# A change to a kernel

A Trainium2 kernel in raw Bass. Each change is traced through the code before it is run; then its result is given, and at the end why.

## The inputs

The reference program's inputs, by name, type and shape:

~~~text
x: float32 [4, 1024, 256]
ctx_768: float32 [4, 77, 192]
L0_xattn_Wq: float32 [256, 512]
L0_xattn_Wk: float32 [192, 512]
L0_xattn_Wv: float32 [192, 512]
L0_xattn_Wo: float32 [512, 256]
L0_xattn_bo: float32 [256]
L0_ffn_gate_w: float32 [256, 8]
L0_ffn_w1: float32 [8, 256, 1024]
L0_ffn_b1: float32 [8, 1024]
L0_ffn_w2: float32 [8, 1024, 256]
L0_ffn_b2: float32 [8, 256]
L1_xattn_Wq: float32 [256, 1024]
L1_xattn_Wk: float32 [192, 1024]
L1_xattn_Wv: float32 [192, 1024]
L1_xattn_Wo: float32 [1024, 256]
L1_xattn_bo: float32 [256]
L1_ffn_Wg: float32 [256, 16]
L1_ffn_bg: float32 [16]
L1_ffn_w1: float32 [16, 256, 256]
L1_ffn_b1: float32 [16, 1]
L1_ffn_w2: float32 [16, 256, 256]
L1_ffn_b2: float32 [16, 1]
L1_ffn_w3: float32 [16, 256, 256]
L1_ffn_b3: float32 [16, 1]
~~~

## The kernel

This version passes the check below. Parts that the changes do not touch are left out, as marked.

~~~python
from contextlib import ExitStack
import concourse.bass as bass
from concourse import mybir
F32 = mybir.dt.float32
F32R = mybir.dt.float32r
U32 = mybir.dt.uint32
ALU = mybir.AluOpType
ACT = mybir.ActivationFunctionType
AX_X = mybir.AxisListType.X
P = 128
B, S, D = 4, 1024, 256
KD = D // P
NT = S // P
NC, DC = 77, 192
CH = DC // 2
DH = 64
GH = 8
GP = GH // 2
GW = GH * NC
HALF = GW // 2
NCH = -(-GW // P)
PW = NCH * P
E0, F0, TOPK0 = 8, 1024, 2
FT = F0 // P
CHK = 512
NCK = S // CHK
TPC = CHK // P
E1, K1 = 16, 64
EPS = 1e-5
LOWEST = -3.0e38
class Program:
    def __init__(self, nc, ctx):
        self.nc, self.ctx = nc, ctx
        self.bank = [ctx.enter_context(nc.psum_tensor(f"bank{i}", [P, 512], F32)) for i in range(8)]
        self.x = self.sb("x_res", [P, B * NT, D])
        self.mean = self.sb("mean", [P, B * NT])
        self.rstd = self.sb("rstd", [P, B * NT])
        self.ident = self.sb("ident", [P, P])
        self.route_w = self.sb("route_w", [P, B, TOPK0])
        self.route_i = self.sb("route_i", [P, B, 8], U32)
        self.ffn_bias = self.sb("ffn_bias", [P, B, D])
        self.carry = self.sb("wait_carry", [P, 256])
        self.carries = 0
        self.one = self.sb("one", [P, 1])
    def wait_apart(self, engine, sem, value):
        engine.wait_ge(sem, value)
        spare = self.carry[:, self.carries:self.carries + 1]
        if engine is self.nc.vector:
            engine.memset(spare, 0.0)
        else:
            engine.tensor_tensor(spare, self.one[:], self.one[:], ALU.mult)
        self.carries += 1
    def sb(self, name, shape, dt=F32):
        return self.ctx.enter_context(self.nc.sbuf_tensor(name, shape, dt))
    def sem(self, name):
        return self.ctx.enter_context(self.nc.semaphore(name))
def load_phase(pr, x_in, ident_in):
    nc = pr.nc
    with ExitStack() as ctx:
        stats = ctx.enter_context(nc.sbuf_tensor("ld_stats", [P, B, NT, 6], F32))
        mv = ctx.enter_context(nc.sbuf_tensor("ld_mv", [P, B, NT, 2], F32))
        ve = ctx.enter_context(nc.sbuf_tensor("ld_ve", [P, B, NT], F32))
        power = ctx.enter_context(nc.sbuf_tensor("ld_power", [P, NT], F32))
        batch_in = [pr.sem(f"ld_batch_in{b}") for b in range(B)]
        ident_ready = pr.sem("ld_ident_in")
        stats_done = pr.sem("ld_stats_done")
        mv_done = pr.sem("ld_mv_done")
        ve_done = pr.sem("ld_ve_done")
        power_set = pr.sem("ld_power_set")
        block = ctx.enter_context(nc.Block())
        @block.sync
        def _(sp):
            for b in range(B):
                sp.dma_start(pr.x[:, bass.ts(b, NT), :],
                             x_in[b].rearrange("(t p) d -> p t d", p=P)).then_inc(batch_in[b], 16)
            sp.dma_start(pr.ident[:], ident_in).then_inc(ident_ready, 16)
            sp.wait_ge(ident_ready, 16)
        @block.vector
        def _(dve):
            for b in range(B):
                dve.wait_ge(batch_in[b], 16)
                for t in range(NT):
                    dve.bn_stats(stats[:, b, t, :], pr.x[:, b * NT + t, :]).then_inc(stats_done, 1)
                for t in range(NT):
                    dve.wait_ge(stats_done, b * NT + t + 1)
                    dve.bn_aggr(mv[:, b, t, :], stats[:, b, t, :]).then_inc(mv_done, 1)
                dve.wait_ge(mv_done, b * NT + NT)
                dve.tensor_copy(pr.mean[:, bass.ts(b, NT)], mv[:, b, :, 0])
                dve.tensor_scalar(ve[:, b, :], mv[:, b, :, 1], EPS, None, ALU.add).then_inc(ve_done, 1)
        @block.gpsimd
        def _(pool):
            pool.memset(pr.one[:], 1.0)
            pool.memset(power[:], -0.5).then_inc(power_set, 1)
            pool.wait_ge(power_set, 1)
            for b in range(B):
                pool.wait_ge(ve_done, b + 1)
                pool.tensor_tensor(pr.rstd[:, bass.ts(b, NT)], ve[:, b, :], power[:], ALU.pow)
        @block.scalar
        def _(act):
            pass
        @block.tensor
        def _(pe):
            pass
def attention_phase(pr, name, heads, ctxT_in, wqT_in, wk_in, wv_in, wo_in, bo_in):
    nc = pr.nc
    groups = heads // GH
    pairs = heads // 2
    bodies = B * groups // 2
    UB = 2 * NT
    PREPS = NT * (2 // groups)
    AHEAD = 2
    LAG_T, LAG_AV, LAG_RES, LAG_ST, LAG_AG, LAG_FIN = 2, 3, 4, 5, 7, 8
    STEPS = UB + LAG_FIN + 1
    n = name
    def place(it, k):
        shift, kk = divmod(k, UB)
        p, t = divmod(kk, NT)
        return ((it + shift) * 2 + p if groups == 1 else it + shift), p, t
    def prep_due(k):
        return groups == 1 or k % UB < NT
    def prep_count(it, k):
        return it * PREPS + (k if groups == 1 else k // UB * NT + k % UB)
    with ExitStack() as ctx:
        def sb(nm, shape, dt=F32):
            return ctx.enter_context(nc.sbuf_tensor(f"{n}.{nm}", shape, dt))
        def sem(nm):
            return pr.sem(f"{n}_{nm}")
        kT = sb("kT", [P, pairs, B * NC])
        vT = sb("vT", [P, pairs, B * NC])
        wqT = sb("wqT", [P, pairs, D])
        wo = sb("wo", [P, pairs, D])
        bo = sb("bo", [P, D])
        vdiag = sb("vdiag", [P, GP * (PW + 2 * NC)])
        kb = sb("kb", [P, GP, NC])
        g_hi = sb("g_hi", [P, 2, KD, GW], F32R)
        g_lo = sb("g_lo", [P, 2, KD, GW], F32R)
        v_hi = sb("v_hi", [P, 2, NCH, D], F32R)
        v_lo = sb("v_lo", [P, 2, NCH, D], F32R)
        xT_hi = sb("xT_hi", [P, KD, S], F32R)
        xT_lo = sb("xT_lo", [P, KD, S], F32R)
        ER = 4
        ex = sb("ex", [P, ER, PW])
        pT = sb("pT", [P, 2, PW])
        pT_hi = sb("pT_hi", [P, 2, PW], F32R)
        pT_lo = sb("pT_lo", [P, 2, PW], F32R)
        xn = sb("xn", [P, 2, D])
        mx = sb("mx", [P, 2, GH])
        sm = sb("sm", [P, 2, GH])
        rc = sb("rc", [P, 2, GH])
        stats = sb("stats", [P, NT, 6])
        mv = sb("mv", [P, 2, NT, 2])
        ve = sb("ve", [P, 2, NT])
        power = sb("power", [P, NT])
        wk = sb("wk", [CH, 2, heads * DH])
        wv = sb("wv", [CH, 2, heads * DH])
        cT = sb("ctxT", [CH, 2, B * NC])
        proj_in, weights_in = sem("proj_in"), sem("weights_in")
        proj_done, proj_copied = sem("proj_done"), sem("proj_copied")
        zeroed, power_set = sem("zeroed"), sem("power_set")
        misc_written, misc_hi, misc_free = sem("misc_written"), sem("misc_hi"), sem("misc_free")
        vdiag_ready = sem("vdiag_ready")
        xn_ready, bo_added = sem("xn_ready"), sem("bo_added")
        sc_done, max_done, sub_done = sem("scores_done"), sem("max_done"), sem("sub_done")
        exp_done, sum_done, rec_done, mul_done = sem("exp_done"), sem("sum_done"), sem("rec_done"), sem("mul_done")
        tr_done, pT_copied, pT_lo_done = sem("probsT_done"), sem("pT_copied"), sem("pT_lo_done")
        av_done, res_done = sem("av_done"), sem("res_done")
        ve_done = sem("ve_done")
        score_bank = [[pr.bank[0], pr.bank[1]], [pr.bank[2], pr.bank[3]]]
        probT_bank = [pr.bank[4], pr.bank[5]]
        av_bank, misc_bank = pr.bank[6], pr.bank[7]
        CPB = 4
        V_USES = [(c, min(2, NCH - c)) for c in range(0, NCH, 2)]
        SETUP = 2 * KD + len(V_USES)
        assert SETUP <= NT
        def uses_of_step(it, k, last):
            uses = []
            if prep_due(k + AHEAD) and not (last and k + AHEAD >= UB):
                uses.append(("prep", k + AHEAD))
            if k % NT < SETUP and not (last and k >= NT):
                uses.append(("setup", k // NT + 1, k % NT))
            return uses
        FIRST_USES = [("setup", 0, j) for j in range(SETUP)] + [("prep", k) for k in range(AHEAD)]
        PER_BODY = PREPS + 2 * SETUP
        def numbered(it, last):
            at, out = len(FIRST_USES) + it * PER_BODY, []
            for k in range(UB):
                now = []
                for use in uses_of_step(it, k, last):
                    now.append((at, use))
                    at = at + 1
                out.append(now)
            return out
        def bodies_of(engine, body):
            body(0, first=True, last=bodies == 1)
            if bodies > 3:
                with engine.Fori(1, bodies - 1) as it:
                    body(it, first=False, last=False)
            elif bodies == 3:
                body(1, first=False, last=False)
            if bodies > 1:
                body(bodies - 1, first=False, last=True)
        def vdiag_rows(lo, off):
            v = vdiag[lo:lo + DH, :].rearrange("p (g z) -> p g z", g=GP)
            return v[:, :, off:off + NC]
        def misc_heads():
            return misc_bank[:, 0:HALF].rearrange("p (h j) -> p h j", h=GP)
        def heads_of(g, p, kd, odd):
            return g[:, p, kd, :].rearrange("p (h o j) -> p h o j", o=2, j=NC)[:, :, odd, :]
        def pass_of(it, q):
            b, p, _ = place(it, q * NT)
            return b, p, (0 if groups == 1 else p)
        block = ctx.enter_context(nc.Block())
        @block.sync
        def _(sp):
            for dst, src, done in ((cT[:], ctxT_in.rearrange("(c p) n -> p c n", p=CH), proj_in),
                                   (wk[:], wk_in.rearrange("(c p) n -> p c n", p=CH), proj_in),
                                   (wv[:], wv_in.rearrange("(c p) n -> p c n", p=CH), proj_in),
                                   (wqT[:], wqT_in.rearrange("(c p) n -> p c n", p=P), weights_in),
                                   (wo[:], wo_in.rearrange("(c p) n -> p c n", p=P), weights_in),
                                   (bo[:], bo_in.to_broadcast([P, D]), weights_in)):
                sp.dma_start(dst, src).then_inc(done, 16)
            sp.wait_ge(proj_in, 48)
            sp.wait_ge(weights_in, 48)
        @block.tensor
        def _(pe):
            pe.wait_ge(proj_in, 48)
            for j in range(2 * pairs):
                if j >= 4:
                    pe.wait_ge(proj_copied, j - 3)
                w = (wk if j < pairs else wv)[:, :, bass.ts(j % pairs, P)]
                for c in range(2):
                    mm = pe.matmul(pr.bank[j % 4][:, 0:B * NC], w[:, c, :], cT[:, c, :], start=(c == 0), stop=(c == 1))
                mm.then_inc(proj_done, 1)
            pe.wait_ge(proj_copied, 2 * pairs)
            pe.wait_ge(weights_in, 48)
            def setup(it, q, j):
                b, p, g = pass_of(it, q)
                if j < 2 * KD:
                    odd, kd = divmod(j, KD)
                    lo = DH * odd
                    for pair in range(GP):
                        mm = pe.matmul(misc_bank[:, bass.ts(pair, NC)], wqT[lo:lo + DH, g * GP + pair, bass.ts(kd, P)],
                                       kb[lo:lo + DH, pair, :], start=True, stop=True)
                else:
                    c0, m = V_USES[j - 2 * KD]
                    for c in range(c0, c0 + m):
                        inside = [h for h in range(GP) if h * 2 * NC < (c + 1) * P and (h + 1) * 2 * NC > c * P]
                        for h in inside:
                            mm = pe.matmul(misc_bank[:, bass.ts(c - c0, D)], vdiag[:, h * PW + c * P:h * PW + c * P + P],
                                           wo[:, g * GP + h, :], start=(h == inside[0]), stop=(h == inside[-1]))
                return mm
            def prep(it, k):
                for kd in range(KD):
                    mm = pe.transpose(misc_bank[:, bass.ts(kd, P)], xn[:, k % 2, bass.ts(kd, P)], pr.ident[:])
                return mm
            def misc(it, at, use):
                if use[0] == "prep":
                    pe.wait_ge(xn_ready, prep_count(it, use[1]) + 1)
                elif use[2] == 0:
                    pe.wait_ge(vdiag_ready, it * 2 + use[1] + 1)
                pe.wait_ge(misc_free, at + 1)
                (prep(it, use[1]) if use[0] == "prep" else setup(it, use[1], use[2])).then_inc(misc_written, 1)
            def scores(it, k, ready):
                u = it * UB + k
                _, p, t = place(it, k)
                pe.wait_ge(sub_done, u + 1)
                pe.wait_ge(misc_free, ready + 1)
                for half in range(2):
                    i = 0
                    for kd in range(KD):
                        for xt, gm in ((xT_hi, g_hi), (xT_lo, g_hi), (xT_hi, g_lo)):
                            mm = pe.matmul(score_bank[k % 2][half][:, 0:HALF], xt[:, kd, bass.ts(t, P)],
                                           gm[:, p, kd, bass.ts(half, HALF)], start=(i == 0), stop=(i == 3 * KD - 1))
                            i += 1
                mm.then_inc(sc_done, 1)
            def probs_transpose(it, k):
                u = it * UB + k
                pe.wait_ge(mul_done, u + 1)
                pe.wait_ge(pT_copied, u + 1)
                for c in range(NCH):
                    bk = probT_bank[c // CPB]
                    mm = pe.transpose(bk[:, bass.ts(c % CPB, P)], ex[:, k % ER, bass.ts(c, P)], pr.ident[:])
                mm.then_inc(tr_done, 1)
            def attend(it, k):
                u = it * UB + k
                _, p, _ = place(it, k)
                pe.wait_ge(pT_lo_done, u + 1)
                pe.wait_ge(res_done, u + 1)
                i = 0
                for c in range(NCH):
                    for pt, vm in ((pT_hi, v_hi), (pT_lo, v_hi), (pT_hi, v_lo)):
                        mm = pe.matmul(av_bank[:, 0:D], pt[:, k % 2, bass.ts(c, P)], vm[:, p, c, :],
                                       start=(i == 0), stop=(i == 3 * NCH - 1))
                        i += 1
                mm.then_inc(av_done, 1)
            for at, use in enumerate(FIRST_USES):
                misc(0, at, use)
            def body(it, first, last):
                uses = numbered(it, last)
                done = len(FIRST_USES) + it * PER_BODY
                for k in range(STEPS if last else UB):
                    if k < UB:
                        for at, use in uses[k][:1]:
                            misc(it, at, use)
                        scores(it, k, done)
                        for at, use in uses[k][1:]:
                            misc(it, at, use)
                        done = done + len(uses[k])
                    if (k >= LAG_T or not first) and k < UB + LAG_T:
                        probs_transpose(it, k - LAG_T)
                    if (k >= LAG_AV or not first) and k < UB + LAG_AV:
                        attend(it, k - LAG_AV)
            bodies_of(pe, body)
        @block.scalar
        def _(act):
            for j in range(2 * pairs):
                act.wait_ge(proj_done, j + 1)
                dst = (kT if j < pairs else vT)[:, j % pairs, :]
                act.activation(dst, pr.bank[j % 4][:, 0:B * NC], ACT.Copy).then_inc(proj_copied, 1)
            def misc(it, at, use):
                act.wait_ge(misc_written, at + 1)
                if use[0] == "prep":
                    t = use[1] % NT
                    ins = act.activation(xT_hi[:, :, bass.ts(t, P)], misc_bank[:, 0:D].rearrange("p (c t) -> p c t", c=KD),
                                         ACT.Copy)
                else:
                    _, p, _ = pass_of(it, use[1])
                    j = use[2]
                    if j < 2 * KD:
                        ins = act.activation(heads_of(g_hi, p, j % KD, j // KD), misc_heads(), ACT.Copy,
                                             scale=float(DH) ** -0.5)
                    else:
                        c0, m = V_USES[j - 2 * KD]
                        ins = act.activation(v_hi[:, p, c0:c0 + m, :].rearrange("p c d -> p (c d)"),
                                             misc_bank[:, 0:m * D], ACT.Copy)
                ins.then_inc(misc_hi, 1)
            def exp(it, k):
                u = it * UB + k
                act.wait_ge(sub_done, u + 3)
                act.activation(ex[:, k % ER, 0:GW], ex[:, k % ER, 0:GW], ACT.Exp).then_inc(exp_done, 1)
            def probT_copy(it, k):
                u = it * UB + k
                act.wait_ge(tr_done, u + 1 + ER)
                act.wait_ge(av_done, u + 1)
                for dst in (pT_hi, pT):
                    act.activation(dst[:, k % 2, 0:CPB * P], probT_bank[0][:], ACT.Copy)
                    ins = act.activation(dst[:, k % 2, CPB * P:PW], probT_bank[1][:, 0:PW - CPB * P], ACT.Copy)
                ins.then_inc(pT_copied, 1)
            act.wait_ge(zeroed, 2)
            for at, use in enumerate(FIRST_USES):
                misc(0, at, use)
            def body(it, first, last):
                uses = numbered(it, last)
                for k in range(UB + LAG_T if last else UB):
                    if k < UB:
                        for at, use in uses[k]:
                            misc(it, at, use)
                    if k >= LAG_T or not first:
                        probT_copy(it, k - LAG_T)
                    if k < UB:
                        exp(it, k)
            bodies_of(act, body)
        @block.vector
        def _(dve):
            dve.memset(vdiag[:], 0.0).then_inc(zeroed, 1)
            dve.memset(ex[:, :, GW:PW], 0.0).then_inc(zeroed, 1)
            dve.sem_inc(sub_done, 2)
            dve.sem_inc(tr_done, ER)
            dve.sem_inc(av_done, 2)
            dve.sem_inc(pT_copied, 1)
            dve.sem_inc(res_done, 1)
            dve.sem_inc(misc_free, 1)
            dve.wait_ge(zeroed, 2)
            dve.wait_ge(proj_copied, 2 * pairs)
            def place_kv(it, q, at):
                b, _, g = pass_of(it, q)
                pr.wait_apart(dve, misc_free, at + 1)
                for odd in range(2):
                    lo = DH * odd
                    dve.tensor_copy(vdiag_rows(lo, NC * odd), vT[lo:lo + DH, g * GP:(g + 1) * GP, bass.ts(b, NC)])
                dve.tensor_copy(kb[:], kT[:, g * GP:(g + 1) * GP, bass.ts(b, NC)]).then_inc(vdiag_ready, 1)
            def misc(it, at, use):
                if use[0] == "prep":
                    cols = bass.ts(use[1] % NT, P)
                    dve.wait_ge(misc_hi, at + 1)
                    ins = dve.tensor_tensor(xT_lo[:, :, cols], misc_bank[:, 0:D].rearrange("p (c t) -> p c t", c=KD),
                                            xT_hi[:, :, cols].bitcast(F32), ALU.subtract)
                else:
                    _, p, _ = pass_of(it, use[1])
                    j = use[2]
                    if j == 0:
                        place_kv(it, use[1], at)
                    dve.wait_ge(misc_hi, at + 1)
                    if j < 2 * KD:
                        ins = dve.scalar_tensor_tensor(out=heads_of(g_lo, p, j % KD, j // KD), in0=misc_heads(),
                                                       scalar=float(DH) ** -0.5,
                                                       in1=heads_of(g_hi, p, j % KD, j // KD).bitcast(F32),
                                                       op0=ALU.mult, op1=ALU.subtract)
                    else:
                        c0, m = V_USES[j - 2 * KD]
                        ins = dve.tensor_tensor(v_lo[:, p, c0:c0 + m, :].rearrange("p c d -> p (c d)"),
                                                misc_bank[:, 0:m * D],
                                                v_hi[:, p, c0:c0 + m, :].bitcast(F32).rearrange("p c d -> p (c d)"),
                                                ALU.subtract)
                ins.then_inc(misc_free, 1)
            def normalise(it, k, at):
                b, _, t = place(it, k)
                dve.wait_ge(misc_written, at)
                dve.tensor_scalar(xn[:, k % 2, :], pr.x[:, b * NT + t, :], pr.mean[:, bass.ds(b * NT + t, 1)],
                                  pr.rstd[:, bass.ds(b * NT + t, 1)], ALU.subtract, ALU.mult).then_inc(xn_ready, 1)
            def score_max(it, k):
                u = it * UB + k
                dve.wait_ge(sc_done, u + 1)
                for half in range(2):
                    rd = dve.tensor_reduce(mx[:, k % 2, bass.ts(half, GH // 2)],
                                           score_bank[k % 2][half][:, 0:HALF].rearrange("p (h j) -> p h j", h=GH // 2),
                                           AX_X, ALU.max)
                rd.then_inc(max_done, 1)
            def score_sub(it, k):
                u = it * UB + k
                dve.wait_ge(max_done, u + 1)
                dve.wait_ge(tr_done, u + 1)
                for half in range(2):
                    m = mx[:, k % 2, bass.ts(half, GH // 2)].unsqueeze(2).to_broadcast([P, GH // 2, NC])
                    ss = dve.tensor_tensor(ex[:, k % ER, bass.ts(half, HALF)].rearrange("p (h j) -> p h j", h=GH // 2),
                                           score_bank[k % 2][half][:, 0:HALF].rearrange("p (h j) -> p h j", h=GH // 2),
                                           m, ALU.subtract)
                ss.then_inc(sub_done, 1)
            def exp_sum(it, k):
                u = it * UB + k
                dve.wait_ge(exp_done, u + 1)
                dve.tensor_reduce(sm[:, k % 2, :], ex[:, k % ER, 0:GW].rearrange("p (h j) -> p h j", h=GH),
                                  AX_X, ALU.add).then_inc(sum_done, 1)
            def exp_rec(it, k):
                u = it * UB + k
                dve.wait_ge(sum_done, u + 1)
                dve.reciprocal(rc[:, k % 2, :], sm[:, k % 2, :]).then_inc(rec_done, 1)
            def residual(it, k):
                u = it * UB + k
                b, _, t = place(it, k)
                dve.wait_ge(av_done, u + 3)
                if prep_due(k):
                    dve.wait_ge(bo_added, prep_count(it, k) + 1)
                xt = pr.x[:, b * NT + t, :]
                dve.tensor_tensor(xt, xt, av_bank[:, 0:D], ALU.add).then_inc(res_done, 1)
            def finishes(k):
                return groups == 1 or k % UB >= NT
            def tile_stats(it, k):
                b, _, t = place(it, k)
                dve.bn_stats(stats[:, t, :], pr.x[:, b * NT + t, :])
            def tile_mean(it, k):
                _, p, t = place(it, k)
                dve.bn_aggr(mv[:, p, t, :], stats[:, t, :])
            def batch_mean(it, k):
                b, p, _ = place(it, k)
                dve.tensor_copy(pr.mean[:, bass.ts(b, NT)], mv[:, p, :, 0])
                dve.tensor_scalar(ve[:, p, :], mv[:, p, :, 1], EPS, None, ALU.add).then_inc(ve_done, 1)
            for at, use in enumerate(FIRST_USES):
                if use[0] == "prep":
                    normalise(0, use[1], at)
                misc(0, at, use)
            normalise(0, AHEAD, len(FIRST_USES) - 1)
            def body(it, first, last):
                uses = numbered(it, last)
                done = len(FIRST_USES) + it * PER_BODY
                for k in range(STEPS if last else UB):
                    if (k >= 1 or not first) and k <= UB:
                        exp_sum(it, k - 1)
                    if (k >= LAG_RES or not first) and k < UB + LAG_RES:
                        residual(it, k - LAG_RES)
                    if (k >= 1 or not first) and k <= UB:
                        exp_rec(it, k - 1)
                    if (k >= LAG_ST or not first) and finishes(k - LAG_ST) and k < UB + LAG_ST:
                        if k >= UB + LAG_RES:
                            pr.wait_apart(dve, res_done, it * UB + k - LAG_ST + 2)
                        tile_stats(it, k - LAG_ST)
                    if (k >= LAG_AG or not first) and finishes(k - LAG_AG) and k < UB + LAG_AG:
                        if k >= UB + LAG_RES:
                            dve.drain()
                        tile_mean(it, k - LAG_AG)
                    if (k >= LAG_FIN or not first) and finishes(k - LAG_FIN) and (k - LAG_FIN) % NT == NT - 1:
                        if k >= UB + LAG_RES:
                            dve.drain()
                        batch_mean(it, k - LAG_FIN)
                    if k < UB:
                        for at, use in uses[k][:1]:
                            misc(it, at, use)
                        if prep_due(k + AHEAD + 1) and not (last and k + AHEAD + 1 >= UB):
                            normalise(it, k + AHEAD + 1, done + 1)
                        score_max(it, k)
                        for at, use in uses[k][1:]:
                            misc(it, at, use)
                        score_sub(it, k)
                        done = done + len(uses[k])
            bodies_of(dve, body)
        @block.gpsimd
        def _(pool):
            pool.memset(power[:], -0.5).then_inc(power_set, 1)
            pool.wait_ge(power_set, 1)
            pool.wait_ge(weights_in, 48)
            def normalise_probs(it, k):
                u = it * UB + k
                pool.wait_ge(rec_done, u + 1)
                e3 = ex[:, k % ER, 0:GW].rearrange("p (h j) -> p h j", h=GH)
                pool.tensor_tensor(e3, e3, rc[:, k % 2, :].unsqueeze(2).to_broadcast([P, GH, NC]),
                                   ALU.mult).then_inc(mul_done, 1)
            def probT_lo(it, k):
                u = it * UB + k
                pool.wait_ge(pT_copied, u + 2)
                pool.tensor_tensor(pT_lo[:, k % 2, :], pT[:, k % 2, :], pT_hi[:, k % 2, :].bitcast(F32),
                                   ALU.subtract).then_inc(pT_lo_done, 1)
            def add_bo(it, k):
                b, _, t = place(it, k)
                pr.wait_apart(pool, xn_ready, prep_count(it, k) + 1)
                xt = pr.x[:, b * NT + t, :]
                pool.tensor_tensor(xt, xt, bo[:], ALU.add).then_inc(bo_added, 1)
            def rstd(it, k):
                b, p, _ = place(it, k)
                count = it * (2 // groups) + (k // NT if groups == 1 else k // UB) + 1
                pr.wait_apart(pool, ve_done, count)
                pool.tensor_tensor(pr.rstd[:, bass.ts(b, NT)], ve[:, p, :], power[:], ALU.pow)
            for k in range(AHEAD):
                add_bo(0, k)
            def body(it, first, last):
                for k in range(STEPS if last else UB):
                    if (k >= 1 or not first) and k <= UB:
                        normalise_probs(it, k - 1)
                    if (k >= LAG_T or not first) and k < UB + LAG_T:
                        probT_lo(it, k - LAG_T)
                    if k < UB and prep_due(k + AHEAD) and not (last and k + AHEAD >= UB):
                        add_bo(it, k + AHEAD)
                    if (k >= LAG_FIN or not first) and (groups == 1 or (k - LAG_FIN) % UB >= NT) and (k - LAG_FIN) % NT == NT - 1:
                        rstd(it, k - LAG_FIN)
            bodies_of(pool, body)
def router_phase(pr, gate_in, b2_in, iota_in):
    nc = pr.nc
    with ExitStack() as ctx:
        def sb(nm, shape, dt=F32):
            return ctx.enter_context(nc.sbuf_tensor(f"rt.{nm}", shape, dt))
        def sem(nm):
            return pr.sem(f"rt_{nm}")
        XR = 4
        STEPS = 8 + 4 * B
        xn = sb("xn", [P, XR, D])
        ones = sb("ones", [P, 1])
        gate = sb("gate", [P, KD, E0])
        b2 = sb("b2", [E0, D])
        iota = sb("iota", [P, E0])
        meanT = sb("meanT", [P, B, KD, P])
        top = sb("top", [P, B, 8])
        neg = sb("neg", [P, B])
        ez = sb("ez", [P, B, E0])
        tot = sb("tot", [P, B])
        rtot = sb("rtot", [P, B])
        probs = sb("probs", [P, B, E0])
        topi = sb("topi", [P, B, 8])
        pair = sb("pair", [P, B])
        rpair = sb("rpair", [P, B])
        hit = sb("hit", [P, B, TOPK0, E0])
        comb = sb("comb", [P, B, E0])
        combT = sb("combT", [E0, B, P])
        const_in, ones_set = sem("const_in"), sem("ones_set")
        xn_ready, summed = sem("xn_ready"), sem("summed")
        mean_copied, logits_done = sem("mean_copied"), sem("logits_done")
        step, exp_done = sem("step"), sem("exp_done")
        combT_done, combT_copied, bias_done = sem("combT_done"), sem("combT_copied"), sem("bias_done")
        mean_bank, logit_bank, comb_bank = pr.bank[0], pr.bank[1], pr.bank[2]
        bias_bank = [pr.bank[3], pr.bank[4]]
        block = ctx.enter_context(nc.Block())
        @block.sync
        def _(sp):
            sp.dma_start(gate[:], gate_in.rearrange("(c p) e -> p c e", p=P)).then_inc(const_in, 16)
            sp.dma_start(b2[:], b2_in).then_inc(const_in, 16)
            sp.dma_start(iota[:], iota_in).then_inc(const_in, 16)
            sp.wait_ge(const_in, 48)
        @block.tensor
        def _(pe):
            pe.wait_ge(ones_set, 1)
            for b in range(B):
                for t in range(NT):
                    i = b * NT + t
                    pe.wait_ge(xn_ready, i + 1)
                    for kd in range(KD):
                        mm = pe.matmul(mean_bank[:, b * KD + kd:b * KD + kd + 1], xn[:, i % XR, bass.ts(kd, P)], ones[:],
                                       start=(i == 0 and kd == 0), stop=(t == NT - 1), skip_group_check=True)
                    mm.then_inc(summed, 1)
            pe.wait_ge(mean_copied, 1)
            pe.wait_ge(const_in, 48)
            for b in range(B):
                for kd in range(KD):
                    mm = pe.matmul(logit_bank[:, bass.ts(b, E0)], meanT[:, b, kd, :], gate[:, kd, :],
                                   start=(kd == 0), stop=(kd == KD - 1))
            mm.then_inc(logits_done, 1)
            pe.wait_ge(step, STEPS)
            for b in range(B):
                mm = pe.transpose(comb_bank[0:E0, bass.ts(b, P)], comb[:, b, :], pr.ident[:])
            mm.then_inc(combT_done, 1)
            pe.wait_ge(combT_copied, 1)
            for b in range(B):
                mm = pe.matmul(bias_bank[b // 2][:, bass.ts(b % 2, D)], combT[:, b, :], b2[:], start=True, stop=True)
            mm.then_inc(bias_done, 1)
        @block.vector
        def _(dve):
            dve.memset(ones[:], 1.0).then_inc(ones_set, 1)
            for i in range(B * NT):
                if i >= XR:
                    dve.wait_ge(summed, i - XR + 1)
                dve.tensor_scalar(xn[:, i % XR, :], pr.x[:, i, :], pr.mean[:, i:i + 1], pr.rstd[:, i:i + 1],
                                  ALU.subtract, ALU.mult).then_inc(xn_ready, 1)
            dve.wait_ge(summed, B * NT)
            dve.tensor_scalar(meanT[:].rearrange("p b k m -> p (b k) m"),
                              mean_bank[:, 0:B * KD].unsqueeze(2).to_broadcast([P, B * KD, P]), 1.0 / S, None,
                              ALU.mult).then_inc(mean_copied, 1)
            dve.wait_ge(logits_done, 1)
            lg = logit_bank[:, 0:B * E0].rearrange("p (b e) -> p b e", b=B)
            count = [0]
            def then(ins):
                count[0] += 1
                ins.then_inc(step, 1)
                dve.wait_ge(step, count[0])
            def each(n):
                return n.unsqueeze(2).to_broadcast([P, B, E0])
            then(dve.tensor_reduce(neg[:], lg, AX_X, ALU.max))
            then(dve.tensor_tensor(ez[:], lg, each(neg[:]), ALU.subtract))
            dve.wait_ge(exp_done, 1)
            then(dve.tensor_reduce(tot[:], ez[:], AX_X, ALU.add))
            then(dve.reciprocal(rtot[:], tot[:]))
            then(dve.tensor_tensor(probs[:], ez[:], each(rtot[:]), ALU.mult))
            for b in range(B):
                then(dve.max(top[:, b, :], probs[:, b, :]))
                then(dve.max_index(pr.route_i[:, b, :], top[:, b, :], probs[:, b, :]))
            then(dve.tensor_copy(topi[:], pr.route_i[:]))
            then(dve.tensor_tensor(pair[:], top[:, :, 0], top[:, :, 1], ALU.add))
            then(dve.reciprocal(rpair[:], pair[:]))
            dve.tensor_tensor(pr.route_w[:], top[:, :, 0:TOPK0], rpair[:].unsqueeze(2).to_broadcast([P, B, TOPK0]),
                              ALU.mult).then_inc(bias_done, 2)
            dve.wait_ge(bias_done, 2)
            for b in range(B):
                dve.tensor_scalar(hit[:, b, 0, :], iota[:], topi[:, b, 0:1], pr.route_w[:, b, 0:1], ALU.is_equal, ALU.mult)
                then(dve.tensor_scalar(hit[:, b, 1, :], iota[:], topi[:, b, 1:2], pr.route_w[:, b, 1:2],
                                       ALU.is_equal, ALU.mult))
                then(dve.tensor_tensor(comb[:, b, :], hit[:, b, 0, :], hit[:, b, 1, :], ALU.add))
            assert count[0] == STEPS, count
            dve.wait_ge(combT_done, 1)
            dve.tensor_copy(combT[:].rearrange("e b p -> e (b p)"), comb_bank[0:E0, 0:B * P]).then_inc(combT_copied, 1)
            dve.wait_ge(bias_done, 3)
            for h in range(2):
                dve.tensor_copy(pr.ffn_bias[:, 2 * h:2 * h + 2, :].rearrange("p b d -> p (b d)"), bias_bank[h][:])
        @block.scalar
        def _(act):
            act.wait_ge(step, 2)
            act.activation(ez[:], ez[:], ACT.Exp).then_inc(exp_done, 1)
        @block.gpsimd
        def _(pool):
            pass
def ffn0_phase(pr, w1_in, b1_in, w2_in):
    nc = pr.nc
    JOBS = TOPK0
    SP_PIECES = 8
    W1C = KD * F0
    WC = W1C + FT * D
    PIECE = WC // SP_PIECES
    HT = JOBS * NCK * FT
    with ExitStack() as ctx:
        def sb(nm, shape, dt=F32):
            return ctx.enter_context(nc.sbuf_tensor(f"f0.{nm}", shape, dt))
        def sem(nm):
            return pr.sem(f"f0_{nm}")
# ... lines 669 to 692 left out
        def w1_of(w, j, kd, f):
            return w[:, j, kd * F0 + f * P:kd * F0 + f * P + P]
        def w2_of(w, j, f):
            return w[:, j, W1C + f * D:W1C + f * D + D]
# ... lines 697 to 711 left out
        def _(pe):
            def prep(b, t):
                pe.wait_ge(xn_ready, b * NT + t + 1)
                pe.wait_ge(xT_lo_done, b * NT + t + 1)
                for kd in range(KD):
                    mm = pe.transpose(t_bank[t % 2][:, bass.ts(kd, P)], xn[:, t % 2, bass.ts(kd, P)], pr.ident[:])
                mm.then_inc(xT_written, 1)
            def hidden(b, i):
                j, c, f = i // (NCK * FT), i // FT % NCK, i % FT
                if i % (NCK * FT) == 0:
                    pe.wait_ge(raw_free, b * (JOBS * SP_PIECES) + (j + 1) * SP_PIECES + 1)
                if j == 0 and f == 0:
                    pe.wait_ge(xT_lo_done, b * NT + (c + 1) * TPC + 2)
                pe.wait_ge(gelu_done, b * HT + i + 1)
# ... lines 726 to 732 left out
            def output(b, i):
                j, c, f = i // (NCK * FT), i // FT % NCK, i % FT
                pe.wait_ge(h_lo_done, b * HT + i + 3)
                for t in range(TPC):
                    if f == 0:
                        pe.wait_ge(y_read, b * (HT // FT * TPC) + (i // FT) * TPC + t - TPC + 1 + TPC)
                    n = 0
                    for ht, wt in ((h_hi, w_hi), (h_lo, w_hi), (h_hi, w_lo)):
                        mm = pe.matmul(y_bank[t][:, 0:D], ht[:, i % 2, bass.ts(t, P)], w2_of(wt, j, f),
                                       start=(f == 0 and n == 0), stop=(f == FT - 1 and n == 2))
                        n += 1
                mm.then_inc(y_step, 1)
# ... lines 745 to 754 left out
            def split_hi(b, piece):
                j, q = divmod(piece, SP_PIECES)
                if q == 0:
                    act.wait_ge(raw_in, b * (32 * JOBS) + 32 * (j + 1))
                    act.wait_ge(y_step, b * HT + 2)
                act.activation(w_hi[:, j, bass.ts(q, PIECE)], raw[:, bass.ts(q, PIECE)], ACT.Copy).then_inc(raw_hi, 1)
            def prep(b, t):
                act.wait_ge(xT_written, b * NT + t + 1)
                act.activation(xT_hi[:, :, bass.ts(t, P)], t_bank[t % 2][:, 0:D].rearrange("p (c t) -> p c t", c=KD),
                               ACT.Copy).then_inc(xT_hi_done, 1)
            def gelu(b, i):
                j, f = i // (NCK * FT), i % FT
                act.wait_ge(h_done, b * HT + i + 1)
                act.wait_ge(h_lo_done, b * HT + i + 1)
                if i == 0:
                    act.wait_ge(b1_in_done, b * (16 * JOBS) + 16 * JOBS)
                act.activation(hid[:, i % 2, :], h_bank[i % 2][:], ACT.Gelu, bias=b1[:, j, f:f + 1]).then_inc(gelu_done, 1)
# ... lines 772 to 781 left out
        def _(dve):
# ... lines 783 to 787 left out
            dve.sem_inc(y_step, 2)
            def normalise(b, t):
                dve.wait_ge(xT_written, b * NT + t - 1) if t >= 2 else None
                col = bass.ds(b * NT + t, 1)
                dve.tensor_scalar(xn[:, t % 2, :], pr.x[:, b * NT + t, :], pr.mean[:, col], pr.rstd[:, col],
                                  ALU.subtract, ALU.mult).then_inc(xn_ready, 1)
            def prep_lo(b, t):
                dve.wait_ge(xT_hi_done, b * NT + t + 1)
                cols = bass.ts(t, P)
                dve.tensor_tensor(xT_lo[:, :, cols], t_bank[t % 2][:, 0:D].rearrange("p (c t) -> p c t", c=KD),
                                  xT_hi[:, :, cols].bitcast(F32), ALU.subtract).then_inc(xT_lo_done, 1)
            def split_lo(b, piece):
                j, q = divmod(piece, SP_PIECES)
                dve.wait_ge(raw_hi, b * (JOBS * SP_PIECES) + piece + 1)
                cols = bass.ts(q, PIECE)
                dve.tensor_tensor(w_lo[:, j, cols], raw[:, cols], w_hi[:, j, cols].bitcast(F32),
                                  ALU.subtract).then_inc(raw_free, 1)
            def split_hidden(b, i):
                dve.wait_ge(gelu_done, b * HT + i + 3)
                dve.wait_ge(y_step, b * HT + i + 1)
                dve.tensor_copy(h_hi[:, i % 2, :], hid[:, i % 2, :]).then_inc(h_hi_done, 1)
                dve.wait_ge(h_hi_done, b * HT + i + 1)
                dve.tensor_tensor(h_lo[:, i % 2, :], hid[:, i % 2, :], h_hi[:, i % 2, :].bitcast(F32),
                                  ALU.subtract).then_inc(h_lo_done, 1)
            def residual(b, i):
                j, c = i // (NCK * FT), i // FT % NCK
                dve.wait_ge(y_step, b * HT + i + 3)
                for t in range(TPC):
                    xt = pr.x[:, b * NT + c * TPC + t, :]
                    if j == 0:
                        dve.wait_ge(bias_added, b * NT + c * TPC + t + 1)
                    elif t == 0:
                        dve.wait_ge(y_read, b * (JOBS * NCK * TPC) + TPC * (NCK + c + 1))
                    dve.scalar_tensor_tensor(out=xt, in0=y_bank[t][:, 0:D], scalar=pr.route_w[:, b, j:j + 1], in1=xt,
                                             op0=ALU.mult, op1=ALU.add).then_inc(y_read, 1)
            def batch_stats(b):
                pr.wait_apart(dve, rstd_done, b + 1)
                pr.wait_apart(dve, y_read, (b + 1) * (JOBS * NCK * TPC) + TPC)
                for t in range(NT):
                    dve.bn_stats(stats[:, t, :], pr.x[:, b * NT + t, :]).then_inc(stats_done, 1)
                pr.wait_apart(dve, stats_done, b * NT + NT)
                for t in range(NT):
                    dve.bn_aggr(mv[:, t, :], stats[:, t, :]).then_inc(mv_done, 1)
                pr.wait_apart(dve, mv_done, b * NT + NT)
                dve.tensor_copy(pr.mean[:, bass.ts(b, NT)], mv[:, :, 0])
                dve.tensor_scalar(ve[:], mv[:, :, 1], EPS, None, ALU.add).then_inc(ve_done, 1)
            with dve.Fori(0, B) as b:
                for t in range(NT):
                    normalise(b, t)
                    if t >= 1:
                        prep_lo(b, t - 1)
# ... lines 839 to 841 left out
                for i in range(HT + 1):
                    if i < HT:
                        split_hidden(b, i)
                        if i < SP_PIECES:
                            split_lo(b, SP_PIECES + i)
                    if i >= 1 and i % FT == 0:
                        residual(b, i - 1)
                batch_stats(b)
        @block.gpsimd
        def _(pool):
            pool.memset(power[:], -0.5).then_inc(rstd_done, 1)
            pool.wait_ge(rstd_done, 1)
            with pool.Fori(0, B) as b:
                for t in range(NT):
                    pr.wait_apart(pool, xn_ready, b * NT + t + 1)
                    xt = pr.x[:, b * NT + t, :]
                    pool.tensor_tensor(xt, xt, pr.ffn_bias[:, b, :], ALU.add).then_inc(bias_added, 1)
                pr.wait_apart(pool, ve_done, b + 1)
                pool.tensor_tensor(pr.rstd[:, bass.ts(b, NT)], ve[:], power[:], ALU.pow).then_inc(rstd_done, 1)
def expert_choice_phase(pr, y_out, xn_dram, wg_in, bg_in, w1_in, b1_in, w2_in, b2_in, w3_in, b3_in):
    nc = pr.nc
    Q = B // 2
    ER = 32
    WC = 3 * KD * D
    GT = Q * P
    with ExitStack() as outer:
        def osb(nm, shape, dt=F32):
            return outer.enter_context(nc.sbuf_tensor(f"f1.{nm}", shape, dt))
        rows = osb("rows", [P, Q, E1], U32)
        gatew = osb("gatew", [P, Q, E1])
        with ExitStack() as ctx:
            def sb(nm, shape, dt=F32):
                return ctx.enter_context(nc.sbuf_tensor(f"f1c.{nm}", shape, dt))
            def sem(nm):
                return pr.sem(f"f1c_{nm}")
            XR = 8
# ... lines 878 to 904 left out
            def _(sp):
                sp.dma_start(wg[:], wg_in.rearrange("(c p) e -> p c e", p=P)).then_inc(const_in, 16)
                sp.dma_start(bg[:], bg_in).then_inc(const_in, 16)
                for b in range(B):
                    sp.dma_start(y_out[b].rearrange("(t p) d -> p t d", p=P),
                                 pr.x[:, b * NT:(b + 1) * NT, :]).then_inc(x_written, 16)
                for i in range(B * NT):
                    sp.wait_ge(xn_ready, i + 1)
                    sp.dma_start(xn_dram[i * P:(i + 1) * P, :], xn[:, i % XR, :]).then_inc(xn_sent[i % XR], 16)
                for i in range(XR):
                    sp.wait_ge(xn_sent[i], 16 * (B * NT // XR))
                sp.wait_ge(x_written, 16 * B)
# ... lines 917 to 939 left out
            def _(act):
                for i in range(B * NT):
                    act.wait_ge(tr_done, i + 1)
                    c, t = divmod(i, TPC)
                    if t == 0 and c >= 2:
                        act.wait_ge(logits_done, c - 1)
                    act.activation(xT[:, c % 2, :, bass.ts(t, P)],
                                   t_bank[i % 2][:, 0:D].rearrange("p (k t) -> p k t", k=KD), ACT.Copy).then_inc(xT_copied, 1)
                act.wait_ge(nmax_done, 1)
                act.activation(ex[:], lg[:], ACT.Exp, bias=nmax[:], accum_out=tot[:]).then_inc(exp_done, 1)
                act.wait_ge(ev_done, 1)
                act.activation(ev[:], vals[:], ACT.Exp, bias=nmax[:]).then_inc(ev_done, 1)
# ... lines 952 to 962 left out
                def then(ins):
                    count[0] += 1
                    ins.then_inc(step, 1)
                    dve.wait_ge(step, count[0])
# ... lines 967 to 997 left out
            def _(pool):
                pass
        with ExitStack() as ctx:
            def sb(nm, shape, dt=F32):
                return ctx.enter_context(nc.sbuf_tensor(f"f1.{nm}", shape, dt))
            def sem(nm):
                return pr.sem(f"f1_{nm}")
# ... lines 1005 to 1031 left out
            PAIRS = E1 // 2
            def w_of(w, s, layer, kd, cols):
                base = (layer * KD + kd) * D
                return w[:, s, base + cols.start:base + cols.stop]
            @block.sync
            def _(sp):
                for n, bi in enumerate((b1_in, b2_in, b3_in)):
                    sp.dma_start(bias[:, n, :], bi.to_broadcast([P, E1])).then_inc(bias_in, 16)
                with sp.Fori(0, PAIRS) as it:
                    for s in range(2):
                        sp.wait_ge(w_lo_done, it * 2 + s + 1)
                        for n, w in enumerate((w1_in, w2_in, w3_in)):
                            sp.dma_start(raw[:, s, bass.ts(n, KD * D)].rearrange("p (c o) -> p c o", c=KD),
                                         w[bass.ds(it * 2 + s, 1)].rearrange("e (c p) o -> p (e c) o", p=P)).then_inc(raw_in[s], 16)
                for s in range(2):
                    sp.wait_ge(raw_in[s], 48 * PAIRS)
                sp.wait_ge(bias_in, 48)
            @block.gpsimd
            def _(pool):
                def fetch(it, s):
                    e = it * 2 + s
                    pr.wait_apart(pool, in_T, e + 1)
                    pool.tensor_copy(cur_in[:, s, :], rows[:, :, bass.ds(e, 1)].rearrange("p q o -> p (q o)")).then_inc(cur_set, 1)
                    pr.wait_apart(pool, cur_set, e + 1)
                    for q in range(Q):
                        pool.indirect_dma_start(xg[:, s, q, :], None, xn_dram,
                                                bass.IndirectOffsetOnAxis(ap=cur_in[:, s, q:q + 1], axis=0)).then_inc(xg_in[s][q], 16)
# ... lines 1059 to 1082 left out
            def _(pe):
                def turn(it, s):
                    e = it * 2 + s
                    for q in range(Q):
                        pe.wait_ge(xg_in[s][q], it * 16 + 16)
                    pe.wait_ge(in_lo, e + 1)
                    for kd in range(KD):
                        for q in range(Q):
                            mm = pe.transpose(t_bank[s][:, kd * GT + q * P:kd * GT + q * P + P],
                                              xg[:, s, q, bass.ts(kd, P)], pr.ident[:])
                    mm.then_inc(in_T, 1)
                def layer(it, s, n):
# ... lines 1095 to 1108 left out
                    mm.then_inc(h_done, 1)
                def last(it, s):
                    e = it * 2 + s
                    pe.wait_ge(h_lo, it * 4 + 2 + s + 1)
                    pe.wait_ge(y_out_ready, e + 1)
                    for q in range(Q):
                        i = 0
                        for kd in range(KD):
                            for wt, at in ((w_hi, a_hi), (w_hi, a_lo), (w_lo, a_hi)):
                                mm = pe.matmul(y_bank[s][:, bass.ts(q, D)], at[:, s, kd, bass.ts(q, P)],
                                               w_of(wt, s, 2, kd, slice(0, D)), start=(i == 0), stop=(i == 3 * KD - 1))
                                i += 1
                    mm.then_inc(y_done, 1)
                with pe.Fori(0, PAIRS) as it:
# ... lines 1123 to 1127 left out
                    for s in range(2):
                        last(it, s)
            @block.scalar
            def _(act):
                def split_weights(it, s):
                    act.wait_ge(raw_in[s], it * 48 + 48)
                    act.wait_ge(y_done, it * 2 + s + 1)
                    act.activation(w_hi[:, s, :], raw[:, s, :], ACT.Copy).then_inc(w_hi_done, 1)
                def input_hi(it, s):
                    act.wait_ge(in_T, it * 2 + s + 3)
                    act.activation(a_hi[:, s, :, :].rearrange("p c t -> p (c t)"), t_bank[s][:], ACT.Copy).then_inc(in_hi, 1)
                def relu(it, s, n):
                    k = it * 4 + n * 2 + s
                    act.wait_ge(h_done, k + 1)
                    act.activation(act_f[:, s, :], h_bank[s][:], ACT.Relu,
                                   bias=bias_now[:, s, n:n + 1]).then_inc(relu_done, 1)
                    act.wait_ge(relu_done, k + 1)
                    act.activation(a_hi[:, s, :, :].rearrange("p c t -> p (c t)"), act_f[:, s, :], ACT.Copy).then_inc(h_hi, 1)
                act.wait_ge(bias_in, 48)
                with act.Fori(0, PAIRS) as it:
# ... lines 1148 to 1151 left out
                    for n in range(2):
                        for s in range(2):
                            if n == 0 and s == 0:
                                act.wait_ge(bias_set, it + 1)
                            relu(it, s, n)
# ... lines 1157 to 1189 left out
def build(nc, x_in, ident_in, iota_in, ctxT_in, a0, gate_in, f0, a1, f1, xn_dram, y_out, upto=9):
# ... lines 1191 to 1206 left out
                def _(sp):
                    for b in range(B):
                        sp.dma_start(y_out[b].rearrange("(t p) d -> p t d", p=P),
                                     pr.x[:, b * NT:(b + 1) * NT, :]).then_inc(out_written, 16)
                    sp.wait_ge(out_written, 16 * B)
def layout(inputs):
    import numpy as np
    def arr(name):
        return np.asarray(inputs[name])
    def whole(a):
        return np.ascontiguousarray(a)
# ... lines 1218 to 1237 left out
    out["f1_bg"] = np.tile(np.concatenate([arr("L1_ffn_bg"), pad[0]]), B).reshape(P, 1)
# ... lines 1239 to 1242 left out
def build_all(nc, a, out, upto=9):
    att = [[a[f"a{n}_{w}"] for w in ("wqT", "wk", "wv", "wo", "bo")] for n in (0, 1)]
    build(nc, a["x_in"], a["ident_in"], a["iota_in"], a["ctxT_in"], att[0], a["gate_in"],
          [a["f0_w1"], a["f0_b1"], a["f0_w2"], a["f0_b2"]], att[1],
          [a[k] for k in ("f1_wg", "f1_bg", "f1_w1", "f1_b1", "f1_w2", "f1_b2", "f1_w3", "f1_b3")],
          nc.dram_tensor("xn_rows", [B * S, D], F32).ap(), out, upto)
def kernel(**inputs):
    import numpy as np
    from concourse import bacc
    from concourse.bass_utils import run_bass_kernel_spmd
    nc = bacc.Bacc("TRN2", target_bir_lowering=False, num_devices=1)
    arrays = layout(inputs)
    aps = {k: nc.dram_tensor(k, v.shape, mybir.dt.from_np(v.dtype), kind="ExternalInput").ap() for k, v in arrays.items()}
    out = nc.dram_tensor("out", (B, S, D), F32, kind="ExternalOutput").ap()
    build_all(nc, aps, out)
    r = run_bass_kernel_spmd(nc, [arrays], core_ids=[0])
    return np.asarray(r.results[0]["out"])
~~~

## The check

Each version is built for the chip and then run in the instruction-level simulator with its race detector on. The run must end, and the outputs must be finite and agree with the reference within bounds. A version can fail by a data race, a semaphore race, a deadlock, NaN or inf, wrong values, a read of memory that it has not written, or a refusal by the build. The simulator fills memory that was never written with NaN and refuses most reads of bytes that still belong to an earlier tile. The race detector takes semaphore waits and drains, with what follows from them, as order. Queue order serves between TensorE's matmuls and transposes, except in the row-tile case below; on another engine it does not order a compute instruction's write after an earlier compute instruction's read, whatever the distance. It also counts as data races, when nothing orders them, two engines on one PSUM bank and 32-partition quadrant, reads included; two matmuls from different row tiles of one tiling mode into one bank and quadrant; and two Pool instructions in which different Q7 cores both read or both write the same 16 partitions, the cores being counted from each operand's start partition. A wait on an engine's compute instruction covers its earlier compute instructions. Most reads of SBUF or PSUM bytes last written under another tensor's name are refused, padding included.

## Change 1, to the kernel above

~~~diff
--- before.py
+++ after.py
@@ -464,12 +464,6 @@
                 uses = numbered(it, last)
                 done = len(FIRST_USES) + it * PER_BODY
                 for k in range(STEPS if last else UB):
-                    if (k >= 1 or not first) and k <= UB:
-                        exp_sum(it, k - 1)
-                    if (k >= LAG_RES or not first) and k < UB + LAG_RES:
-                        residual(it, k - LAG_RES)
-                    if (k >= 1 or not first) and k <= UB:
-                        exp_rec(it, k - 1)
                     if (k >= LAG_ST or not first) and finishes(k - LAG_ST) and k < UB + LAG_ST:
                         if k >= UB + LAG_RES:
                             pr.wait_apart(dve, res_done, it * UB + k - LAG_ST + 2)
@@ -482,14 +476,22 @@
                         if k >= UB + LAG_RES:
                             dve.drain()
                         batch_mean(it, k - LAG_FIN)
+                    if prep_due(k + AHEAD + 1) and not (last and k + AHEAD + 1 >= UB):
+                        normalise(it, k + AHEAD + 1, done)
+                    if (k >= LAG_RES or not first) and k < UB + LAG_RES:
+                        residual(it, k - LAG_RES)
                     if k < UB:
                         for at, use in uses[k][:1]:
                             misc(it, at, use)
-                        if prep_due(k + AHEAD + 1) and not (last and k + AHEAD + 1 >= UB):
-                            normalise(it, k + AHEAD + 1, done + 1)
                         score_max(it, k)
+                    if (k >= 1 or not first) and k <= UB:
+                        exp_sum(it, k - 1)
+                    if k < UB:
                         for at, use in uses[k][1:]:
                             misc(it, at, use)
+                    if (k >= 1 or not first) and k <= UB:
+                        exp_rec(it, k - 1)
+                    if k < UB:
                         score_sub(it, k)
                         done = done + len(uses[k])
             bodies_of(dve, body)
~~~

### Trace

1. The diff has two hunks, both in the VectorE `body` of `attention_phase`.
- Hunk 1 removes `exp_sum`, `residual` and `exp_rec` from the head of step k. `tile_stats`, `tile_mean` and `batch_mean` now open the step. Touched: `pr.x`, `stats`, `mv`, `ve`, `pr.mean`.
- Hunk 2 moves `normalise` ahead of the first `misc`, out of `if k < UB`, with argument `done` in place of `done + 1`. `residual` follows it. `exp_sum` goes after `score_max`, and `exp_rec` after the later `misc` uses. Touched: `xn`, `misc_written`, `xn_ready`, `sm`, `rc`, `ex`, `av_bank`. No new names, shapes or operands appear.

2. Constants: NT = 8, UB = 16, AHEAD = 2, SETUP = 2·2 + 3 = 7, and `FIRST_USES` has 9 entries (setups at 0..6, preps at 7 and 8). `heads` is passed from the left-out part of `build`, so both groups = 1 and groups = 2 are traced.

3. The guard of `normalise` outside `k < UB`. Steps with k ≥ 16 occur only when `last`. There `last and k + 3 >= UB` holds, so the call is skipped and the count of `xn_ready` is unchanged.

4. `normalise(it, k+3, done)` writes `xn[:, (k+3) % 2, :]` after `dve.wait_ge(misc_written, at)`. The last reader of that slot is the TensorE `prep` of unit k+1.
- First body, k = 0: done = 9, unit 3, slot 1. The prep of unit 1 is use 8 and raises `misc_written` to 9, so the wait for 9 covers it.
- k = 1: done = 11, unit 4, slot 0. The prep of unit 2 is use 9 and gives 10, which is covered.
- Middle trip, groups = 1, it = 1, k = 0: done = 9 + 30 = 39, and the prep of unit 17 is use 38.
- groups = 2, k = 13: unit 16, whose slot was last read by the prep of unit 6, long since counted.
Does the wait deadlock? `done` counts only uses of earlier steps, which VectorE already met through `misc_hi`. It does not, and `xn` is safe.

5. `tile_stats(it, k-5)` reads `pr.x[:, b*NT+t, :]`, which `residual` of the same unit wrote one step earlier. For k < 20 it has no wait of its own, because `wait_apart(dve, res_done, ...)` stands under `k >= UB + LAG_RES`. The old order ran `residual(k-4)` first, with `dve.wait_ge(av_done, u + 3)`. That waits for `attend(k-4)`, and `attend` waits `res_done >= u + 1`. With the preset of 1, that is completion of `residual(k-5)`. This chain was the order. In the new code `tile_stats(k-5)` comes before `residual(k-4)`.

6. Do the waits between `residual(k-5)` in step k-1 and `tile_stats(k-5)` in step k replace that chain? Take groups = 1, k = 5, with `residual(0)` in step 4.
- `misc_hi` for use 17 (prep of unit 6): TensorE issued it after waiting `xn_ready` for unit 6, written in step 3, and after `attend(0)`, which needed only the preset `res_done`.
- `sc_done >= 5`: `scores(4)` waits `sub_done >= 5` (unit 2) and `misc_free >= 18` (use 16, step 3). All of these precede `residual(0)`.
- `misc_hi` for use 18: TensorE's `misc` waits `misc_free >= at + 1 = 19`, which with the preset is the VectorE `misc` of use 17. That instruction now stands after `residual(0)`, and a wait on a compute instruction covers that engine's earlier compute instructions.
- `score_sub(4)` waits `max_done >= 5`, which `score_max(4)` raises on VectorE itself, after `residual(0)`. This holds on every step below 16, with one use or two.
For k ≤ 16 the read is therefore ordered by `dve.wait_ge(max_done, u + 1)`.

7. The tail of the last body has no `score_sub`. At k = 16 the order is `tile_stats(11)`, `tile_mean(9)`, `residual(12)`, `exp_sum(15)`, `exp_rec(15)`. `exp_rec` waits `sum_done` from `exp_sum(15)`, which follows `residual(12)`, so `tile_stats(12)` at k = 17 is covered.
At k = 17 the order is `tile_stats(12)`, `tile_mean(10)`, `residual(13)`, and nothing follows because `k <= UB` fails. At k = 18, `tile_stats(13)` is the very next VectorE instruction. Since 18 < 20 there is no `wait_apart`, and `finishes(13)` is true for both group counts. `bn_stats` reads the tile that `residual(13)` has just written, with no wait or drain between them. The Trainium skill, page "VectorE: DVE Perf Modes", reports stale reads measured on trn2 for two consecutive VectorE ops, the second reading what the first wrote, with no semaphore between them. k = 19 repeats this with unit 14. At k = 20 the wait for `res_done >= it*16 + 17` covers unit 15.

8. Remaining places.
- `tile_mean(k-7)` reads `stats` from step k-2. At k = 18 those were written at k = 16 and are covered by the `sum_done` wait.
- `normalise(k+3)` reads `pr.mean` and `pr.rstd` of a later batch, while `batch_mean` writes a finished one. The columns differ.
- `rc` slot (k-1) % 2: `exp_rec(k-1)` follows `score_sub(k-1)`, whose `tr_done` wait reaches only unit k-5. Where `residual(k-4)` runs, it waits for `attend(k-4)`, which TensorE issues after `probs_transpose(k-3)` and its `mul_done` wait for unit k-3, so the slot is free; at k = 3 of the first body, `exp_sum(2)` waits for `exp(2)`, which stands behind `probT_copy(0)` and its `tr_done` wait, so it is free there too.
- `exp_sum(k-1)` needs only `score_sub(k-1)` and ScalarE work on uses already written, so no cycle arises.

9. The steady state is ordered and no deadlock was found. The unordered pair `residual(13)` and `tile_stats(13)` on `pr.x` occurs on every schedule, in the tail of the first attention phase. The forecast is a data race reported there.

Verdict before the run: it fails with a data race (chance of passing: 7 in 100).

### Result

The version failed with a data race.

~~~text
RaceCondition: Single-core race (core 0)
READ(x_res) without proper synchronization with prior op WRITE(x_res) which is DVE instruction #466, but this READ is only synchronized with DVE instructions through #462.
Prior Instruction I-2827 : DVE TensorTensor wait:S[a0_bo_added]>=30 out=[dt.float32@x_res_set+7424:[[8192, 128], [1, 256]]] in=[dt.float32@x_res_set+7424:[[8192, 128], [1, 256]], dt.float32@bank6_set:[[512, 128], [1, 256]]] op=AluOpType.add  update:S[a0_res_done]++1
Current Instruction I-2828 : DVE BNStats out=[dt.float32@a0.stats_set+30:[[48, 128], [1, 6]]] in=[dt.float32@x_res_set+7424:[[8192, 128], [1, 256]]] 
~~~

## Trying a fix

Step 7 found this. Offset 7424 is tile 29, unit 13 of the last body; I-2827 is residual(13), I-2828 tile_stats(13). Moving residual behind tile_stats exposed units 13 and 14. The existing res_done wait must start at k = 18, leaving the new order intact.

~~~diff
--- before.py
+++ after.py
@@ -466,5 +466,5 @@
                 for k in range(STEPS if last else UB):
                     if (k >= LAG_ST or not first) and finishes(k - LAG_ST) and k < UB + LAG_ST:
-                        if k >= UB + LAG_RES:
+                        if k >= UB + 2:
                             pr.wait_apart(dve, res_done, it * UB + k - LAG_ST + 2)
                         tile_stats(it, k - LAG_ST)
~~~

With the preset of 1, the count it * UB + k - LAG_ST + 2 is exactly residual(k-5), already issued one step earlier, so no cycle arises. At k = 19 the same wait also covers the stats written at k = 17. Two more carry columns per attention phase appear to fit well within 256. The remaining risk is a fault in the second phase that the first one hid; the traced steady state makes that unlikely. Chance of passing: 90 in 100.

The patched version passed the check.

The run confirms that `wait_apart` on `res_done` at steps 18 and 19 orders units 13 and 14, and that no further fault shows in this check; the patched version was not run on a chip. This is a cure that keeps the whole new order and gives up only the free start of those two reads. "must start at k = 18" is too strong: a `dve.drain()` at both steps would order them too.

## Why change 1 failed

The deciding rule is that queue order on VectorE does not order a read after an earlier write. The message applies it. The Trainium skill, page "VectorE: DVE Perf Modes", reports stale reads measured on trn2 for consecutive VectorE ops without a semaphore, so a chip would likely be harmed too (this pair not run on a chip).

Before the change, `residual` of the next unit stood between the two, and its `av_done` wait rested on `attend`, which had waited on `res_done`.

The trace in hindsight. Step 7 decided it and named the exact pair, after step 5 identified the lost `av_done` chain. Two statements are false without changing the verdict. Step 4 calls it = 1 with groups = 1 a middle trip, but `bodies` is 2 there, so it = 1 is the last body; its counts 39 and 38 hold. Step 8 says `exp_sum(k-1)` needs only `score_sub(k-1)` and ScalarE work on uses already written, but `exp(k-1)` also stands behind `probT_copy(k-3)` with its `tr_done` and `av_done` waits; these rest on earlier steps, so no cycle arises. Step 6's "with one use or two" leaves out the steps with none, such as k = 14 and k = 15 of the last body; `score_max` and `score_sub` run there too, so its conclusion holds. Step 2 left `groups` open because `heads` comes from the left-out part of `build`, and step 9's "first attention phase" also rested on those lines. The message settles both: the phase is `a0`, and a `bo_added` wait on unit 13 occurs only with groups = 1. The second race of step 7, unit 14 at k = 19, went unreported since the run stopped earlier. The patched version lacks it, because `tile_stats(14)` now stands behind `res_done >= it*16 + 16`.

To carry over. When stages of a software-pipelined VectorE body are reordered, list the drain steps of the last body one by one, because waits that order a same-engine read after a write in steady state drop out there. Recheck each guard such as `k >= UB + LAG_RES` against the new order.
